# A change to a kernel

A Trainium2 kernel in raw Bass. Each change is traced through the code before it is run; then its result is given, and at the end why.

## The inputs

From the reference program:

~~~python
kernel_name = 'mk_adj_resnorm_d2_adj_r2_602e7c'
_drawn_inputs = setup_inputs
def setup_inputs(seed: int=0):
    np.random.seed(seed)
    _w = jnp.asarray
    def _rec_inputs():
        import jax
        import jax.numpy as jnp
        _gk = jax.random.key(seed)
        x = -0.0002928 + 1 * jax.random.normal(jax.random.fold_in(_gk, 1), (8, 1024, 128), jnp.float32)
        _w = (1.0 + jnp.arange(1024, dtype=jnp.float32)) ** (-0.5)
        _w = _w / _w.mean()
        _pij = jnp.clip(0.0078125 * _w[:, None] * _w[None, :], 0.0, 1.0)
        _a = jax.random.uniform(jax.random.fold_in(_gk, 2), (8, 1024, 1024)) < _pij
        _a = jnp.logical_or(_a, jnp.swapaxes(_a, -1, -2))
        _a = jnp.logical_or(_a, jnp.eye(1024, dtype=bool))
        _af = _a.astype(jnp.float32)
        _af = _af * jax.random.uniform(jax.random.fold_in(_gk, 3), (8, 1024, 1024), jnp.float32, 0.05, 5.22011)
        adj = _af
        return (x, adj)
    x, adj = _rec_inputs()
    def _L0_gnn_setup():
        import jax, jax.numpy as jnp
        import numpy as np
        NEG_SLOPE = -0.2
        MASK_VAL = -9000000000000000.0
        key = jax.random.key(seed)
        k1, k2, k3, k4 = jax.random.split(key, 4)
        B, N, F, O = (8, 1024, 128, 128)
        x = jax.random.normal(k1, (B, N, F), dtype=jnp.float32)
        adj = jax.random.normal(k2, (B, N, N), dtype=jnp.float32)
        bw = 1.414 * np.sqrt(6.0 / (F + O))
        W_a = jax.random.uniform(k3, (F, O), minval=-bw, maxval=bw, dtype=jnp.float32)
        bb = 1.414 * np.sqrt(6.0 / (1 + O))
        bias = jax.random.uniform(k4, (1, O), minval=-bb, maxval=bb, dtype=jnp.float32)
        return {'x': x, 'adj': adj, 'W_a': W_a, 'bias': bias}
    _L0_gnn_all = _L0_gnn_setup()
    _L0_gnn_in = {k: v for k, v in _L0_gnn_all.items() if k in ('W_a', 'bias')}
    del _L0_gnn_all
    def _L1_gnn_setup():
        import jax, jax.numpy as jnp
        import numpy as np
        key = jax.random.key(seed)
        k1, k2, k3, k4 = jax.random.split(key, 4)
        B, N, F_in, F_out = (8, 1024, 128, 128)
        x = jax.random.normal(k1, (B, N, F_in), dtype=jnp.float32)
        adj = jax.random.uniform(k2, (B, N, N), dtype=jnp.float32)
        stdv = 1.0 / np.sqrt(F_out)
        weight = jax.random.uniform(k3, (F_in, F_out), dtype=jnp.float32, minval=-stdv, maxval=stdv)
        bias = jax.random.uniform(k4, (F_out,), dtype=jnp.float32, minval=-stdv, maxval=stdv)
        return {'x': x, 'adj': adj, 'weight': weight, 'bias': bias}
    _L1_gnn_all = _L1_gnn_setup()
    _L1_gnn_in = {k: v for k, v in _L1_gnn_all.items() if k in ('weight', 'bias')}
    del _L1_gnn_all
    return {'x': x, 'adj': adj, 'L0_gnn_W_a': _L0_gnn_in['W_a'], 'L0_gnn_bias': _L0_gnn_in['bias'], 'L1_gnn_weight': _L1_gnn_in['weight'], 'L1_gnn_bias': _L1_gnn_in['bias']}
def setup_inputs(seed=0):
    import zlib
    import numpy as np
    out = dict(_drawn_inputs(seed))
    spreads = {}
    factors = {'L0_gnn_W_a': 200.0, 'L1_gnn_bias': 7.665}
    for name, (base, spread) in spreads.items():
        noise = np.random.default_rng([zlib.crc32(name.encode()), seed]).standard_normal(out[name].shape)
        drawn = base * np.exp(spread * noise) if base else spread * noise
        out[name] = jnp.asarray(drawn.astype(out[name].dtype))
    for name, factor in factors.items():
        out[name] = (out[name] * factor).astype(out[name].dtype)
    return out
~~~

## The kernel

This version passes the check below. Parts that the changes do not touch are left out, as marked.

~~~python
from contextlib import ExitStack
import concourse.bass as bass
from concourse import mybir
F32 = mybir.dt.float32
F32R = mybir.dt.float32r
BF16 = mybir.dt.bfloat16
ALU = mybir.AluOpType
ACT = mybir.ActivationFunctionType
P = 128
SLOPE = -0.2
MASKED = -2.0 ** 126
TOP = 3.0e38
EPS = 1e-5
OLD, NEXT, OWN = "old", "next", "own"
class Step:
    def __init__(self, j, parity, old=True, next=True, own=True):
        self.j, self.parity, self.old, self.next, self.own = j, parity, old, next, own
class Ring:
    BANKS = 4
    def __init__(self, plan):
        self.plan = plan
        self.first = [item for part, item in plan if part == NEXT]
        self.old = sum(part == OLD for part, _ in plan)
    def place(self, step, item):
        if step is None:
            return self.first.index(item), 0
        has = {OWN: step.own, OLD: step.old, NEXT: step.next}
# ... lines 28 to 32 left out
    def number(self, step, item):
        index, j = self.place(step, item)
        return j * len(self.plan) + index
# ... lines 36 to 40 left out
def gnn_kernel(nc, x, adj, w_a, bias0, weight, bias1, out):
    B, N, F = x.shape
    T = N // P
    HT = T // 2
    HN = N // 2
    QT = T // 4
    QN = N // 4
    CH = 2
    NCH = T // CH
# ... lines 50 to 63 stand in the diff
    with ExitStack() as ctx:
        def sb(name, shape, dt=F32):
            return ctx.enter_context(nc.sbuf_tensor(name, shape, dt))
        def psum(name, shape, dt=F32):
            return ctx.enter_context(nc.psum_tensor(name, shape, dt))
        def sem(name):
            return ctx.enter_context(nc.semaphore(name))
# ... lines 71 to 77 left out
        x_nat = sb("x_nat", [P, 2, T, F])
        x_hi = sb("x_hi", [P, T, F], F32R)
        x_lo = sb("x_lo", [P, T, F], F32R)
        xp_t = sb("xp_t", [P, T, P])
        xp = sb("xp", [P, T, F])
# ... lines 83 to 87 left out
        u_t = sb("u_t", [P, HN])
# ... lines 89 to 119 left out
        const_in = sem("const_in")
        adj_in = [sem(f"adj_in{c}") for c in range(NCH)]
        x_in = [sem(f"x_in{g}") for g in range(2)]
        out_done = [sem(f"out_done{g}") for g in range(2)]
        setup = sem("setup")
        ring_full, hi_ready = sem("ring_full"), sem("hi_ready")
        bank_free = [sem(f"bank_free{b}") for b in range(Ring.BANKS)]
        score_full = sem("score_full")
        relu_ready = sem("relu_ready")
        mask_ready = sem("mask_ready")
        lrelu_ready = sem("lrelu_ready")
        negv_half, negv_ready = sem("negv_half"), sem("negv_ready")
        p_ready = sem("p_ready")
        h_full, ht_ready = sem("h_full"), sem("ht_ready")
        gram_full, gram_ready = sem("gram_full"), sem("gram_ready")
# ... lines 135 to 141 stand in the diff
        stat2_ready, rstd2_ready = sem("stat2_ready"), sem("rstd2_ready")
        out_ready = [sem(f"out_ready{g}") for g in range(2)]
        rmag_ready, xs_ready, xs_split = sem("rmag_ready"), sem("xs_ready"), sem("xs_split")
        rtotal_ready, y_ready = sem("rtotal_ready"), sem("y_ready")
        half_stats1, half_stats2 = sem("half_stats1"), sem("half_stats2")
        eps1_ready, eps2_ready = sem("eps1_ready"), sem("eps2_ready")
        mean_negated, shift_ready = sem("mean_negated"), sem("shift_ready")
        def steps(eng, one_step):
# ... lines 150 to 153 left out
            one_step(Step(B - 1, (B - 1) % 2, next=False))
            one_step(Step(B, B % 2, next=False, own=False))
        met = {"sp": sem("met_sp"), "pool": sem("met_pool"), "dve": sem("met_dve")}
        def hold(eng, name):
            eng.sem_inc(met[name], 1)
        def wait_full(eng, step, item):
            eng.wait_ge(ring_full, ring.number(step, item) + 1)
            return banks[:, ring.bank(step, item)]
        def wait_taken(eng, step, *items, into=None):
            last = {ring.bank(step, item): item for item in items}
            for bank, item in last.items():
                if into is None or bank != ring.bank(step, into):
                    eng.wait_ge(bank_free[bank], ring.turn(step, item) + 1)
        def freed(step, item):
            return bank_free[ring.bank(step, item)]
# ... lines 169 to 174 left out
        def _(sp):
            def load_adj(c, j, parity):
                sp.dma_start(adj_nat[:, parity, c], adj[j, c * CH * P:(c + 1) * CH * P, :]
                             .rearrange("(t p) m -> p t m", p=P)).then_inc(adj_in[c], 16)
            def load_x(g, j, parity):
                sp.dma_start(x_nat[:, parity, g * HT:(g + 1) * HT], x[j, g * HN:(g + 1) * HN, :]
                             .rearrange("(t p) f -> p t f", p=P)).then_inc(x_in[g], 16)
            load_x(0, 0, 0)
            load_x(1, 0, 0)
            sp.dma_start(wa_sb[:], w_a).then_inc(const_in, 16)
            sp.dma_start(w1_sb[:], weight).then_inc(const_in, 16)
            sp.dma_start(b0_sb[:], bias0.broadcast_to([P, F])).then_inc(const_in, 16)
            sp.dma_start(b1_sb[:], bias1.rearrange("(a f) -> a f", a=1).broadcast_to([P, F])).then_inc(const_in, 16)
            for c in range(NCH):
                load_adj(c, 0, 0)
            def one_step(st):
                def next_adj(c):
                    if not st.next:
                        return
                    if st.old:
                        sp.wait_ge(ring_full, ring.number(st, ("adjT", CH * c + CH - 1, 1)) + 1)
                        hold(sp, "sp")
                    sp.wait_ge(mask_ready, st.j * T + (CH * c + 1))
                    hold(sp, "sp")
                    load_adj(c, st.j + 1, 1 - st.parity)
                def store(half):
                    if not st.old:
                        return
                    sp.wait_ge(out_ready[half], st.j)
# ... lines 204 to 217 stand in the diff
                next_adj(NCH - 1)
                store(1)
            steps(sp, one_step)
            for half in range(2):
                sp.wait_ge(out_done[half], 16 * (B + 1))
        @block.tensor
        def _(pe):
            def opened(step, item):
                turn = ring.turn(step, item)
                if step is not None and step.old or turn > 0:
                    pe.wait_ge(bank_free[ring.bank(step, item)], turn)
                return banks[:, ring.bank(step, item)]
            def transposes(dst, tiles):
                for t, tile in enumerate(tiles):
                    mm = pe.transpose(dst[:, t * P:(t + 1) * P], tile, ident[:])
                mm.then_inc(ring_full, 1)
            def prep_xT(step, j, parity, g):
                dst = opened(step, ("xT", g))
                pe.wait_ge(x_in[g], (j + 1) * 16)
                transposes(dst, [x_nat[:, parity, g * HT + t, :] for t in range(HT)])
            def prep_xp(step, g):
                dst = opened(step, ("xp", g))
                wait_taken(pe, step, ("xT", g), into=("xp", g))
                for t in range(HT):
                    mm = pe.matmul(dst[:, t * F:(t + 1) * F], xp_t[:, g * HT + t, :], wa_sb[:], start=True, stop=True)
# ... lines 243 to 250 stand in the diff
            def prep_xpT(step, g):
                dst = opened(step, ("xpT", g))
                wait_taken(pe, step, ("xp", g), into=("xpT", g))
                transposes(dst, [xp[:, g * HT + t, :] for t in range(HT)])
            def prep_y(step, j):
                pe.wait_ge(gram_ready, j + 1)
                for g in range(2):
                    dst = opened(step, ("y", g))
                    wait_taken(pe, step, ("xpT", g), into=("y", g))
                    for t in range(HT):
                        mm = pe.matmul(dst[:, t * F:(t + 1) * F], xp_t[:, g * HT + t, :], gram[:], start=True, stop=True)
                    mm.then_inc(ring_full, 1)
            def prep_xsT(step, j):
                pe.wait_ge(xs_ready, j + 1)
                for g in range(2):
                    transposes(opened(step, ("xsT", g)), [xp[:, g * HT + t, :] for t in range(HT)])
            def transpose_adj(st, i):
                if not st.old:
                    return
                for g in range(2):
                    transposes(opened(st, ("adjT", i, g)),
# ... lines 272 to 285 left out
            def transpose_p(st, i, j):
                pe.wait_ge(p_ready, j * T + i + 1)
                for g in range(2):
                    transposes(opened(st, ("pT", i, g)),
                               [score[:, i % 2, m * P:(m + 1) * P] for m in range(g * HT, (g + 1) * HT)])
# ... lines 291 to 297 left out
            def attend(st, q, j, any_before):
                wait_taken(pe, st, ("pT", q * QT + QT - 1, 0), ("pT", q * QT + QT - 1, 1))
                if any_before:
                    pe.wait_ge(ht_ready, j * 4 + q)
                if q == 0:
                    pe.wait_ge(xlo_ready, j + 1)
                split_product(h_ps, (x_hi, x_lo), (p_hi[:, q % 2], p_lo[:, q % 2])).then_inc(h_full, 1)
            def transpose_h(st, j, q):
                pe.wait_ge(ht_ready, j * 4 + q + 1)
                transposes(opened(st, ("h", q)), [h_t[:, q % 2, t * P:(t + 1) * P] for t in range(QT)])
            def aggregate(st, j, q):
                if q == 0:
                    pe.wait_ge(x1lo_ready, j * 2 + 2)
# ... lines 311 to 318 stand in the diff
                pe.wait_ge(ut_ready, j * 4 + 2 * half + 2)
                for t in range(HT):
                    mm = pe.matmul(dst[:, t * F:(t + 1) * F], u_t[:, t * P:(t + 1) * P], w1_sb[:], start=True, stop=True)
                mm.then_inc(ring_full, 1)
            pe.wait_ge(setup, 3)
            pe.wait_ge(const_in, 64)
            prep_xT(None, 0, 0, 0)
            prep_xT(None, 0, 0, 1)
            prep_xp(None, 0)
            prep_xp(None, 1)
            prep_xpT(None, 0)
            prep_xpT(None, 1)
            prep_gram(None)
            prep_y(None, 0)
            prep_xsT(None, 0)
            def one_step(st):
                j, old, own, next = st.j, st.old, st.own, st.next
                for i in range(T):
                    if own:
# ... lines 338 to 399 stand in the diff
                        transpose_adj(st, 7)
                    if i == 7:
                        if old:
                            project(st, j - 1, 1)
                        if own:
                            attend(st, 2, j, True)
# ... lines 406 to 411 stand in the diff
            def take_hi(step, item, dst):
                src = wait_full(act, step, item)
                nc.scalar.copy(dst, src if item[0] == "xsT" else tiles_of(src, HT)).then_inc(hi_ready, 1)
            def take_p(st, i, j, any_before):
                q = i // QT
                if i % QT == 0 and (any_before or q >= 2):
                    act.wait_ge(h_full, j * 4 + (q - 1))
                for g in range(2):
                    take_hi(st, ("pT", i, g), p_place(p_hi, i, g))
            def take_adj(st, i):
                if not st.old:
                    return
                if i % QT == 0 and i >= HT:
                    act.wait_ge(u_full, (st.j - 1) * 4 + (i // QT - 1))
                for g in range(2):
                    take_hi(st, ("adjT", i, g), p_place(adj_hi, i, g))
            def take_h(j, q):
                act.wait_ge(h_full, j * 4 + (q + 1))
                nc.scalar.copy(h_t[:, q % 2], h_ps).then_inc(ht_ready, 1)
            def take_u(j, q):
                act.wait_ge(u_full, j * 4 + (q + 1))
                nc.scalar.copy(u_t[:, (q % 2) * QN:(q % 2 + 1) * QN], u_ps).then_inc(ut_ready, 1)
            def take_gram(j):
                act.wait_ge(gram_full, j + 1)
                nc.scalar.copy(gram[:], gram_ps).then_inc(gram_ready, 1)
            def prep_xT(step, g):
                take(step, ("xT", g), xp_t[:, g * HT:(g + 1) * HT, :])
            def prep_xp(step, g):
                take(step, ("xp", g), xp[:, g * HT:(g + 1) * HT, :])
            def prep_xpT(step, g):
                take(step, ("xpT", g), xp_t[:, g * HT:(g + 1) * HT, :])
            def prep_xsT(step, parity):
                for g in range(2):
# ... lines 445 to 451 stand in the diff
                for r in range(HT):
                    last = nc.scalar.activation(z[:, r, :], z[:, r, :], ACT.Identity, scale=rstd2[:, r:r + 1],
                                                bias=shift[:, r:r + 1])
                last.then_inc(out_ready[0], 1)
            def high_x1(j, g):
                act.wait_ge(x1_ready, j * 2 + (g + 1))
                tiles = slice(g * HT, (g + 1) * HT)
                nc.scalar.copy(x1_hi[:, tiles], y[:, tiles]).then_inc(x1hi_ready, 1)
# ... lines 460 to 462 left out
            prep_xT(None, 0)
            prep_xT(None, 1)
            prep_xp(None, 0)
            prep_xp(None, 1)
            prep_xpT(None, 0)
            prep_xpT(None, 1)
            take_gram(0)
            prep_xsT(None, 0)
            def one_step(st):
                j, old, own, next = st.j, st.old, st.own, st.next
                def exponentials(i):
                    if own:
                        act.wait_ge(negv_ready, j * T + i + 1)
                        nc.scalar.activation(score[:, i % 2], score[:, i % 2], ACT.Exp, scale=-1.0,
# ... lines 477 to 482 stand in the diff
                            nc.scalar.activation(score[:, i % 2, hf * HN:(hf + 1) * HN], s_ps[:, hf], ACT.Relu,
                                                 scale=SLOPE - 1.0).then_inc(relu_ready, 1)
# ... lines 485 to 560 stand in the diff
                            take_p(st, 6, j, old)
                        exponentials(i)
                        if old:
                            store_norm(j - 1)
                        if own:
                            take_h(j, 2)
            steps(act, one_step)
        @block.gpsimd
        def _(pool):
# ... lines 570 to 575 left out
            def scale_xp(step, j):
                wait_taken(pool, step, ("y", 1))
                nc.gpsimd.tensor_tensor(rmag[:], magsq[:], neg_half[:], ALU.pow).then_inc(rmag_ready, 1)
                pool.wait_ge(rmag_ready, j + 1)
                nc.gpsimd.tensor_tensor(xp[:], xp[:], rmag[:].unsqueeze(2).broadcast_to([P, T, F]), ALU.mult
                                        ).then_inc(xs_ready, 1)
            def inverse_std(layer, j, g):
# ... lines 583 to 585 left out
                tiles = slice(g * HT, (g + 1) * HT)
                pool.wait_ge(stat_ready, j * 2 + (g + 1))
                hold(pool, "pool")
# ... lines 589 to 599 left out
            def low_x(j, parity):
                pool.wait_ge(xhi_ready, j + 1)
                nc.gpsimd.tensor_tensor(x_lo[:], x_nat[:, parity], x_hi[:].bitcast(F32), ALU.subtract
                                        ).then_inc(xlo_ready, 1)
            def low_x1(j, g):
                pool.wait_ge(x1hi_ready, j * 2 + (g + 1))
                tiles = slice(g * HT, (g + 1) * HT)
                nc.gpsimd.tensor_tensor(x1_lo[:, tiles], y[:, tiles], x1_hi[:, tiles].bitcast(F32), ALU.subtract
                                        ).then_inc(x1lo_ready, 1)
            def start_z(j, g):
                pool.wait_ge(out_done[g], (j + 1) * 16)
                hold(pool, "pool")
                tiles = slice(g * HT, (g + 1) * HT)
                nc.gpsimd.tensor_tensor(z[:, tiles], y[:, tiles], b1_sb[:].unsqueeze(1).broadcast_to([P, HT, F]),
                                        ALU.add).then_inc(z_ready, 1)
            scale_xp(None, 0)
            def one_step(st):
                j = st.j
                for i in range(T):
                    if st.own:
                        pool.wait_ge(mask_ready, j * T + i + 1)
                        for hf in range(2):
                            pool.wait_ge(relu_ready, j * (2 * T) + (2 * i + hf + 1))
# ... lines 623 to 643 stand in the diff
                        inverse_std(1, j - 1, 1)
            steps(pool, one_step)
        @block.vector
        def _(dve):
            def row_mask(j, parity, i):
                if i % CH == 0:
                    dve.wait_ge(adj_in[i // CH], (j + 1) * 16)
                nc.vector.tensor_scalar(maskadd[:, i % 2], adj_nat[:, parity, i // CH, i % CH], 0.0, MASKED,
                                        ALU.is_le, ALU.mult).then_inc(mask_ready, 1)
            def negate_and_max(st, i):
                low = (neg_part[:, i % 2:i % 2 + 1], neg_max[:, st.parity, i:i + 1])
                for hf in range(2):
                    cols = slice(hf * HN, (hf + 1) * HN)
                    dve.wait_ge(lrelu_ready, st.j * (2 * T) + (2 * i + hf + 1))
                    if hf == 1:
                        dve.wait_ge(negv_half, st.j * T + (i + 1))
                    hold(dve, "dve")
                    nc.vector.tensor_tensor_reduce(score[:, i % 2, cols], s_ps[:, hf], score[:, i % 2, cols],
                                                   -1.0, (TOP, low[0])[hf], ALU.add, ALU.min, low[hf]
                                                   ).then_inc((negv_half, negv_ready)[hf], 1)
            def take_lo(step, item, hi, lo):
                dve.wait_ge(hi_ready, split.number(step, item) + 1)
                src = banks[:, ring.bank(step, item)]
                if item[0] != "xsT":
                    src = tiles_of(src, HT)
                nc.vector.tensor_tensor(lo, src, hi.bitcast(F32), ALU.subtract).then_inc(freed(step, item), 1)
            def take_p(st, i):
                for g in range(2):
                    take_lo(st, ("pT", i, g), p_place(p_hi, i, g), p_place(p_lo, i, g))
            def take_adj(st, i):
                if st.old:
                    for g in range(2):
                        take_lo(st, ("adjT", i, g), p_place(adj_hi, i, g), p_place(adj_lo, i, g))
            def norm_squares(step):
                for g in range(2):
                    if g == 1:
                        wait_taken(dve, step, ("y", 0))
                        hold(dve, "dve")
                    src = wait_full(dve, step, ("y", g))
                    for t in range(HT):
                        r = g * HT + t
                        last = nc.vector.tensor_tensor_reduce(exp_h[:, t, :], src[:, t * F:(t + 1) * F], xp[:, r, :],
                                                              1.0, 0.0, ALU.mult, ALU.add, magsq[:, r:r + 1])
                    last.then_inc(freed(step, ("y", g)), 1)
            def split_xsT(step, parity):
                for g in range(2):
                    cols = slice(g * HN, (g + 1) * HN)
                    take_lo(step, ("xsT", g), xs_hi[:, parity, cols], xs_lo[:, parity, cols])
                wait_taken(dve, step, ("xsT", 1))
                dve.sem_inc(xs_split, 1)
            def statistics(src, mean_var, g, j, raw, done):
                tiles = range(g * HT, (g + 1) * HT)
                for r in tiles:
# ... lines 697 to 699 left out
                hold(dve, "dve")
                for r in tiles:
                    last = nc.vector.bn_aggr(mean_var[:, r, :], stats[:, r, :])
                last.then_inc(done, 1)
            def finish_attention(st, j, q, parity):
                dve.wait_ge(p_ready, j * T + (q + 1) * QT)
                tiles = slice(q * QT, (q + 1) * QT)
                nc.vector.reciprocal(rtotal[:, tiles], total[:, parity, tiles]).then_inc(rtotal_ready, 1)
                src = wait_full(dve, st, ("h", q))
                dve.wait_ge(rtotal_ready, j * 4 + (q + 1))
                for t in range(QT):
                    r = q * QT + t
# ... lines 712 to 722 stand in the diff
            def statistics0(j, g):
                dve.wait_ge(y_ready, j * 2 + (g + 1))
# ... lines 725 to 731 left out
            def finish_layer1(st, j, half):
                src = wait_full(dve, st, ("w", half))
                dve.wait_ge(z_ready, j * 2 + (half + 1))
                zh = z[:, half * HT:(half + 1) * HT, :]
                nc.vector.tensor_tensor(zh, tiles_of(src, HT), zh, ALU.add).then_inc(freed(st, ("w", half)), 1)
# ... lines 737 to 748 left out
            norm_squares(None)
            row_mask(0, 0, 0)
            split_xsT(None, 0)
            def one_step(st):
                j, old, own, next = st.j, st.old, st.own, st.next
                for i in range(T):
                    if i == 0:
                        if old:
                            take_p(st, T - 1)
                        if own:
                            negate_and_max(st, i)
# ... lines 760 to 767 stand in the diff
                        if own:
                            take_p(st, 0)
                            negate_and_max(st, i)
# ... lines 771 to 816 stand in the diff
                        take_adj(st, 7)
                        if old:
                            statistics1(st, j - 1, 0)
# ... lines 820 to 828 stand in the diff
                            statistics1(st, j - 1, 1)
                        if next:
                            row_mask(j + 1, 1 - st.parity, 0)
# ... lines 832 to 853 left out
~~~

## The check

Each version is built for the chip and then run in the instruction-level simulator with its race detector on. The run must end, and the outputs must be finite and agree with the reference within bounds. A version can fail by a data race, a semaphore race, a deadlock, NaN or inf, wrong values, a read of memory that it has not written, or a refusal by the build. The simulator fills memory that was never written with NaN and refuses most reads of bytes that still belong to an earlier tile.

## Change 1, to the kernel above

~~~diff
--- before.py
+++ after.py
@@ -50,14 +50,14 @@
     def halves(part, name, *which):
         return [(part, (name,) + which + (g,)) for g in range(2)]
     plan = (
-        halves(OLD, "pT", T - 1) + [(OLD, ("h", 2))] + halves(OLD, "adjT", 0)
-        + [(OLD, ("h", 3))] + halves(OWN, "pT", 0) + halves(OLD, "adjT", 1)
-        + halves(OWN, "pT", 1) + halves(OLD, "adjT", 2) + [(NEXT, ("xT", 0))]
-        + [(NEXT, ("xT", 1)), (NEXT, ("xp", 0))] + halves(OWN, "pT", 2) + halves(OLD, "adjT", 3) + [(NEXT, ("xp", 1))]
-        + [(OWN, ("h", 0))] + halves(OWN, "pT", 3) + halves(NEXT, "xpT") + halves(OLD, "adjT", 4)
-        + [(OLD, ("w", 0))] + halves(OWN, "pT", 4) + halves(NEXT, "y") + halves(OLD, "adjT", 5)
-        + [(OWN, ("h", 1))] + halves(OWN, "pT", 5) + halves(OLD, "adjT", 6) + halves(OLD, "adjT", 7)
-        + halves(NEXT, "xsT") + halves(OWN, "pT", 6) + [(OLD, ("w", 1))]
+        halves(OLD, "pT", T - 1) + [(OLD, ("h", 2))] + halves(NEXT, "xT")
+        + [(OLD, ("h", 3))] + halves(OWN, "pT", 0) + halves(NEXT, "xp")
+        + halves(OWN, "pT", 1) + halves(NEXT, "xpT") + halves(OLD, "adjT", 0)
+        + halves(OWN, "pT", 2) + halves(NEXT, "y") + halves(OLD, "adjT", 1)
+        + [(OWN, ("h", 0))] + halves(OWN, "pT", 3) + halves(OLD, "adjT", 2) + halves(OLD, "adjT", 3)
+        + halves(OWN, "pT", 4) + halves(NEXT, "xsT") + halves(OLD, "adjT", 4) + halves(OLD, "adjT", 5)
+        + [(OLD, ("w", 0)), (OWN, ("h", 1))] + halves(OWN, "pT", 5) + halves(OLD, "adjT", 6) + halves(OLD, "adjT", 7)
+        + halves(OWN, "pT", 6) + [(OLD, ("w", 1))]
     )
     ring = Ring(plan)
     split = Ring([entry for entry in plan if entry[1][0] in ("pT", "adjT", "xsT")])
@@ -135,7 +135,7 @@
         u_full, ut_ready = sem("u_full"), sem("ut_ready")
         xhi_ready, xlo_ready = sem("xhi_ready"), sem("xlo_ready")
         exph_ready = sem("exph_ready")
-        x_used = sem("x_used")
+        high_added, x_used = sem("high_added"), sem("x_used")
         stat1_ready, rstd1_ready = sem("stat1_ready"), sem("rstd1_ready")
         x1_ready, x1hi_ready, x1lo_ready = sem("x1_ready"), sem("x1hi_ready"), sem("x1lo_ready")
         z_ready = sem("z_ready")
@@ -204,14 +204,6 @@
                     hold(sp, "sp")
                     sp.dma_start(out[st.j - 1, half * HN:(half + 1) * HN, :].rearrange("(t p) f -> p t f", p=P),
                                  z[:, half * HT:(half + 1) * HT]).then_inc(out_done[half], 16)
-                if st.next:
-                    for g in range(2):
-                        if st.old:
-                            sp.wait_ge(x_used, (st.j - 1) * 2 + (g + 1))
-                            hold(sp, "sp")
-                        else:
-                            sp.wait_ge(ring_full, ring.number(None, ("xT", g)) + 1)
-                        load_x(g, st.j + 1, 1 - st.parity)
                 for c in range(NCH - 1):
                     next_adj(c)
                 store(0)
@@ -243,8 +235,6 @@
                 mm.then_inc(ring_full, 1)
             def prep_gram(step):
                 wait_taken(pe, step, ("xp", 0), ("xp", 1))
-                if step is not None and step.old:
-                    pe.wait_ge(ut_ready, (step.j - 1) * 4 + 2)
                 for t in range(T):
                     mm = pe.matmul(gram_ps, xp[:, t, :], xp[:, t, :], start=(t == 0), stop=(t == T - 1))
                 mm.then_inc(gram_full, 1)
@@ -311,8 +301,6 @@
                 wait_taken(pe, st, ("adjT", q * QT + QT - 1, 0), ("adjT", q * QT + QT - 1, 1))
                 if q >= 1:
                     pe.wait_ge(ut_ready, j * 4 + q)
-                if q == 2 and st.next:
-                    pe.wait_ge(gram_ready, j + 3)
                 split_product(u_ps, (x1_hi, x1_lo), (adj_hi[:, q % 2], adj_lo[:, q % 2])).then_inc(u_full, 1)
             def project(st, j, half):
                 dst = opened(st, ("w", half))
@@ -338,62 +326,56 @@
                         scores(st, i, j)
                     if i == 1 and old:
                         transpose_h(st, j - 1, 3)
-                    if i == 3:
-                        if next:
-                            prep_xT(st, j + 1, 1 - st.parity, 1)
-                        if own:
-                            attend(st, 0, j, old)
-                        if next:
-                            prep_xp(st, 0)
                     if i == 4:
                         if old:
-                            aggregate(st, j - 1, 1)
+                            aggregate(st, j - 1, 0)
                         if own:
                             transpose_h(st, j, 0)
                     if i == 5:
+                        if old:
+                            aggregate(st, j - 1, 1)
                         if own:
                             attend(st, 1, j, True)
+                    if i == 6:
                         if old:
                             project(st, j - 1, 0)
-                    if i == 6:
-                        if old:
                             aggregate(st, j - 1, 2)
                         if own:
                             transpose_h(st, j, 1)
-                    if i == 7:
-                        if next:
-                            prep_xsT(st, j + 1)
-                        if old:
-                            aggregate(st, j - 1, 3)
+                    if i == 7 and old:
+                        aggregate(st, j - 1, 3)
                     if own and i > 0:
                         transpose_p(st, i - 1, j)
-                    if i == 0 and old:
-                        transpose_p(st, T - 1, j - 1)
-                        transpose_h(st, j - 1, 2)
+                    if i == 0:
+                        if old:
+                            transpose_p(st, T - 1, j - 1)
+                            transpose_h(st, j - 1, 2)
+                            attend(st, 3, j - 1, True)
+                        if next:
+                            for g in range(2):
+                                prep_xT(st, j + 1, 1 - st.parity, g)
+                    if i == 1 and next:
+                        for g in range(2):
+                            prep_xp(st, g)
+                    if i == 2:
+                        if next:
+                            prep_gram(st)
+                            for g in range(2):
+                                prep_xpT(st, g)
                         transpose_adj(st, 0)
-                        attend(st, 3, j - 1, True)
-                    if i == 1:
+                    if i == 3:
+                        if next:
+                            prep_y(st, j + 1)
                         transpose_adj(st, 1)
-                    if i == 2:
+                        if own:
+                            attend(st, 0, j, old)
+                    if i == 4:
                         transpose_adj(st, 2)
-                        if next:
-                            prep_xT(st, j + 1, 1 - st.parity, 0)
-                    if i == 3:
                         transpose_adj(st, 3)
-                        if old:
-                            aggregate(st, j - 1, 0)
-                        if next:
-                            prep_xp(st, 1)
-                    if i == 4:
-                        if next:
-                            prep_xpT(st, 0)
-                            prep_xpT(st, 1)
+                    if i == 5:
+                        if next:
+                            prep_xsT(st, j + 1)
                         transpose_adj(st, 4)
-                        if next:
-                            prep_gram(st)
-                    if i == 5:
-                        if next:
-                            prep_y(st, j + 1)
                         transpose_adj(st, 5)
                     if i == 6:
                         transpose_adj(st, 6)
@@ -406,6 +388,13 @@
             steps(pe, one_step)
         @block.scalar
         def _(act):
+            def load_x(g, j, parity, any_before):
+                if any_before:
+                    act.wait_ge(xlo_ready, j - 1)
+                else:
+                    act.wait_ge(ring_full, ring.number(None, ("xT", g)) + 1)
+                act.dma_start(x_nat[:, parity, g * HT:(g + 1) * HT], x[j, g * HN:(g + 1) * HN, :]
+                              .rearrange("(t p) f -> p t f", p=P)).then_inc(x_in[g], 16)
             def take(step, item, dst):
                 src = wait_full(act, step, item)
                 nc.scalar.copy(dst, tiles_of(src, HT)).then_inc(freed(step, item), 1)
@@ -445,7 +434,7 @@
                     take_hi(step, ("xsT", g), xs_hi[:, parity, g * HN:(g + 1) * HN])
             def high_x(j, parity, any_before):
                 if any_before:
-                    act.wait_ge(h_full, j * 4)
+                    act.wait_ge(x_used, j * 2)
                 nc.scalar.copy(x_hi[:], x_nat[:, parity]).then_inc(xhi_ready, 1)
             def store_norm(j):
                 act.wait_ge(shift_ready, j + 1)
@@ -477,6 +466,9 @@
                                              bias=neg_max[:, st.parity, i:i + 1],
                                              accum_out=total[:, st.parity, i:i + 1]).then_inc(p_ready, 1)
                 for i in range(T):
+                    if i == 0 and next:
+                        for g in range(2):
+                            load_x(g, j + 1, 1 - st.parity, old)
                     if own:
                         for hf in range(2):
                             act.wait_ge(score_full, j * (2 * T) + (2 * i + hf + 1))
@@ -485,76 +477,72 @@
                     if i == 0:
                         if old:
                             take_p(st, T - 1, j - 1, True)
-                            take_adj(st, 0)
                         exponentials(i)
                         if old:
                             take_h(j - 1, 3)
+                        if next:
+                            for g in range(2):
+                                prep_xT(st, g)
                     if i == 1:
                         if own:
-                            high_x(j, st.parity, old)
                             take_p(st, 0, j, old)
                         if old:
                             exp_of_h(st, 1)
-                            take_adj(st, 1)
+                        if next:
+                            for g in range(2):
+                                prep_xp(st, g)
                         exponentials(i)
                     if i == 2:
                         if own:
+                            high_x(j, st.parity, old)
                             take_p(st, 1, j, old)
-                        take_adj(st, 2)
-                        if next:
-                            prep_xT(st, 0)
                         exponentials(i)
+                        if next:
+                            take_gram(j + 1)
+                            for g in range(2):
+                                prep_xpT(st, g)
+                        take_adj(st, 0)
                         if old:
                             high_x1(j - 1, 0)
                     if i == 3:
+                        if own:
+                            take_p(st, 2, j, old)
                         if old:
                             high_x1(j - 1, 1)
-                        if next:
-                            prep_xT(st, 1)
+                        take_adj(st, 1)
+                        exponentials(i)
                         if own:
                             take_h(j, 0)
-                        if next:
-                            prep_xp(st, 0)
+                    if i == 4:
+                        if old:
+                            take_u(j - 1, 0)
                         exponentials(i)
                         if own:
-                            take_p(st, 2, j, old)
+                            take_p(st, 3, j, old)
+                        take_adj(st, 2)
                         take_adj(st, 3)
-                        if old:
-                            take_u(j - 1, 0)
-                        if next:
-                            prep_xp(st, 1)
-                    if i == 4:
+                    if i == 5:
                         if old:
                             take_u(j - 1, 1)
-                        if own:
-                            take_p(st, 3, j, old)
                         exponentials(i)
-                        if next:
-                            for g in range(2):
-                                prep_xpT(st, g)
+                        if own:
+                            take_h(j, 1)
+                            take_p(st, 4, j, old)
+                        if next:
+                            prep_xsT(st, 1 - st.parity)
                         take_adj(st, 4)
-                    if i == 5:
-                        if next:
-                            take_gram(j + 1)
-                        if own:
-                            take_h(j, 1)
-                        exponentials(i)
-                        if own:
-                            take_p(st, 4, j, old)
                         take_adj(st, 5)
                     if i == 6:
                         if old:
                             take_u(j - 1, 2)
+                        exponentials(i)
                         if own:
                             take_p(st, 5, j, old)
-                        exponentials(i)
                         take_adj(st, 6)
                         if own:
                             exp_of_h(st, 0)
                         take_adj(st, 7)
                     if i == 7:
-                        if next:
-                            prep_xsT(st, 1 - st.parity)
                         if old:
                             take_u(j - 1, 3)
                         if own:
@@ -623,21 +611,23 @@
                             cols = slice(hf * HN, (hf + 1) * HN)
                             nc.gpsimd.tensor_tensor(score[:, i % 2, cols], score[:, i % 2, cols],
                                                     maskadd[:, i % 2, cols], ALU.add).then_inc(lrelu_ready, 1)
-                    if i == 1:
+                    if i == 1 and st.old:
+                        inverse_std(0, j - 1, 0)
+                    if i == 2:
                         if st.own:
                             low_x(j, st.parity)
                         if st.old:
-                            inverse_std(0, j - 1, 0)
-                    if i == 2 and st.old:
-                        inverse_std(0, j - 1, 1)
-                        low_x1(j - 1, 0)
+                            inverse_std(0, j - 1, 1)
+                            low_x1(j - 1, 0)
                     if i == 3 and st.old:
                         low_x1(j - 1, 1)
-                        start_z(j - 1, 0)
-                    if i == 4 and st.old:
+                    if i == 4:
+                        if st.next:
+                            scale_xp(st, j + 1)
+                        if st.old:
+                            start_z(j - 1, 0)
+                    if i == 5 and st.old:
                         start_z(j - 1, 1)
-                    if i == 6 and st.next:
-                        scale_xp(st, j + 1)
                     if i == 7 and st.old:
                         inverse_std(1, j - 1, 0)
                         shift_of_norm(j - 1)
@@ -712,11 +702,14 @@
                     last = nc.vector.scalar_tensor_tensor(y[:, r, :], src[:, t * F:(t + 1) * F], rtotal[:, r:r + 1],
                                                           b0_sb[:], ALU.mult, ALU.add)
                 last.then_inc(freed(st, ("h", q)), 1)
-            def add_residual0(j, g, parity):
+            def add_residual0(j, g):
                 tiles = slice(g * HT, (g + 1) * HT)
                 dve.wait_ge(exph_ready, j * 2 + (g + 1))
-                nc.vector.scalar_tensor_tensor(y[:, tiles], y[:, tiles], 0.0, x_nat[:, parity, tiles], ALU.max, ALU.add
-                                               ).then_inc(x_used, 1)
+                nc.vector.scalar_tensor_tensor(y[:, tiles], y[:, tiles], 0.0, x_hi[:, tiles].bitcast(F32), ALU.max,
+                                               ALU.add).then_inc(high_added, 1)
+                dve.wait_ge(high_added, j * 2 + (g + 1))
+                nc.vector.tensor_tensor(y[:, tiles], y[:, tiles], x_lo[:, tiles].bitcast(F32), ALU.add
+                                        ).then_inc(x_used, 1)
                 dve.wait_ge(x_used, j * 2 + (g + 1))
                 nc.vector.scalar_tensor_tensor(y[:, tiles], exp_h[:], 1.0, y[:, tiles], ALU.min, ALU.add
                                                ).then_inc(y_ready, 1)
@@ -760,8 +753,7 @@
                             row_mask(j, st.parity, i + 1)
                         if old:
                             finish_attention(st, j - 1, 2, 1 - st.parity)
-                            take_adj(st, 0)
-                            add_residual0(j - 1, 0, 1 - st.parity)
+                            add_residual0(j - 1, 0)
                     if i == 1:
                         if old:
                             finish_attention(st, j - 1, 3, 1 - st.parity)
@@ -771,46 +763,51 @@
                             row_mask(j, st.parity, i + 1)
                         if old:
                             statistics0(j - 1, 0)
-                            take_adj(st, 1)
-                            add_residual0(j - 1, 1, 1 - st.parity)
+                            add_residual0(j - 1, 1)
+                    if i == 2:
+                        if old:
                             statistics0(j - 1, 1)
-                    if i == 2:
-                        if own:
-                            row_mask(j, st.parity, i + 1)
+                        if own:
                             take_p(st, 1)
                             negate_and_max(st, i)
-                        take_adj(st, 2)
+                            row_mask(j, st.parity, i + 1)
+                        take_adj(st, 0)
                         if old:
                             layer_norm0(j - 1, 0)
                     if i == 3:
                         if old:
                             layer_norm0(j - 1, 1)
                         if own:
+                            take_p(st, 2)
+                            negate_and_max(st, i)
                             row_mask(j, st.parity, i + 1)
-                            negate_and_max(st, i)
-                            take_p(st, 2)
-                        take_adj(st, 3)
-                    if own and 4 <= i < T - 1:
-                        row_mask(j, st.parity, i + 1)
+                        take_adj(st, 1)
+                        if next:
+                            norm_squares(st)
                     if i == 4:
                         if own:
+                            row_mask(j, st.parity, i + 1)
                             negate_and_max(st, i)
                             finish_attention(st, j, 0, st.parity)
                             take_p(st, 3)
+                        take_adj(st, 2)
+                        take_adj(st, 3)
+                    if i == 5:
+                        if own:
+                            row_mask(j, st.parity, i + 1)
+                            negate_and_max(st, i)
+                            take_p(st, 4)
+                        if next:
+                            split_xsT(st, 1 - st.parity)
                         take_adj(st, 4)
-                    if i == 5:
-                        if own:
+                        take_adj(st, 5)
+                    if i == 6:
+                        if own:
+                            row_mask(j, st.parity, i + 1)
                             negate_and_max(st, i)
                         if old:
                             finish_layer1(st, j - 1, 0)
                         if own:
-                            take_p(st, 4)
-                        take_adj(st, 5)
-                        if next:
-                            norm_squares(st)
-                    if i == 6:
-                        if own:
-                            negate_and_max(st, i)
                             finish_attention(st, j, 1, st.parity)
                             take_p(st, 5)
                         take_adj(st, 6)
@@ -820,9 +817,6 @@
                     if i == 7:
                         if own:
                             negate_and_max(st, i)
-                        if next:
-                            split_xsT(st, 1 - st.parity)
-                        if own:
                             take_p(st, 6)
                         if old:
                             finish_layer1(st, j - 1, 1)
~~~

### Trace

1. The hunks in order.
 - `plan`: the ring items are reordered. The NEXT preparation (xT, xp, xpT, y, xsT) moves earlier and adjT later, over 4 PSUM banks.
 - Semaphore `high_added` is new.
 - SP loses `load_x` and its waits on `x_used` and `ring_full`.
 - `prep_gram` loses a `ut_ready` wait, and `aggregate` loses a `gram_ready` wait.
 - The PE step body is reordered to the new plan.
 - ACT gains `load_x`, an HWDGE DMA into `x_nat` that increments `x_in`.
 - `high_x` waits on `x_used` instead of `h_full` and moves to i=2. The ACT body is reordered.
 - Pool: `low_x` moves to i=2, `scale_xp` from i=6 to i=4, `start_z(.,0)` from i=3 to i=4 and `start_z(.,1)` from i=4 to i=5.
 - DVE: `add_residual0` reads `x_hi` and `x_lo`. `norm_squares` moves from i=5 to i=3, `split_xsT` from i=7 to i=5, and other calls are reordered.

2. Plan against PE order.
 - i=0: pT7, h2, xT. i=1: h3, pT0, xp. i=2: pT1, xpT, adjT0. i=3: pT2, y, adjT1.
 - i=4: h0, pT3, adjT2, adjT3. i=5: pT4, xsT, adjT4, adjT5. i=6: w0, h1, pT5, adjT6, adjT7. i=7: pT6, w1.
 - This is the plan's order item by item. ACT takes the split items in the same order: pT3 before adjT2 and adjT3 at i=4, and pT4, xsT, adjT4, adjT5 at i=5. The numbers agree.

3. `load_x` on ACT. Can it overwrite `x_nat` while someone still reads it?
 - At step j it targets batch j+1 and waits `act.wait_ge(xlo_ready, j - 1)` with argument j+1, so the value needed is j. `low_x(j-1)` gives exactly j.
 - The half overwritten, `1 - st.parity`, held batch j-1. Its readers were PE xT (ACT waited on its `ring_full`), `high_x` on ACT and `low_x`.
 - The residual no longer reads `x_nat`. At step 0 the target half is fresh.
 - The wait is met by Pool at i=2 of step j-1, so it does not block. For `x_in`, batch j's 16 was consumed by PE before xT was taken by ACT, so increments do not mix. This closes.

4. `high_x` and the residual.
 - `act.wait_ge(x_used, j * 2)`: `add_residual0(j-1, 0)` and `(j-1, 1)` give 2j in total, at DVE i=0 and i=1, before ACT's i=2.
 - PE's reads of `x_hi` in `attend(st, 3, j - 1, True)` are covered by `take_h(j - 1, 3)` at ACT i=0, which waits `h_full` for 4j.
 - `low_x` follows `xhi_ready`, so `x_lo` is covered too.
 - In `add_residual0` the y updates are chained by `high_added` at 2j+g+1, then `x_used`. hi + lo restores x. Both operands are fp32 bitcasts in SBUF, legal for VectorE.

5. Removed gram/u waits. Does `prep_gram` at i=2 meet a pending `u_ps` reader?
 - The last `u_ps` use is `aggregate(.., 3)` at i=7 of the previous step. `project(.., 1)` at i=7 waits `ut_ready` for `j*4 + 2*half + 2`, which is four per batch, on PE before the next step.
 - In the other direction, `prep_y` at i=3 waits `gram_ready`, ahead of `aggregate(.., 0)` at i=4. Both directions close.

6. Moved `norm_squares` writes scratch into `exp_h`.
 - At DVE i=3, the last reader, `add_residual0(.,1)`, ran on DVE at i=1. Its `y_ready` was carried on by `statistics0`, which waits for it.
 - The next writer, `exp_of_h(st, 0)` at ACT i=6, comes after ACT's `prep_xsT` at i=5, which depends on the y frees through `scale_xp` and `xs_ready`. Ordered.

7. Deadlock check on the moved waits.
 - Pool i=4 `scale_xp` needs ("y",1) from DVE i=3. DVE i=3 needs Pool's masks for i=3 only.
 - Pool i=2 `low_x1(.,0)` needs ACT's `high_x1` at i=2, after `exponentials(2)`, whose masks Pool adds earlier in the same trip.
 - ACT's `take_gram` needs PE i=2 work that needs only xp taken at ACT i=1.
 - No cycle appears.

8. `start_z` moved. It reads `y[:, tiles]`, for g=0 tiles 0 to 3 (HT=4). The next writer of tiles 0 and 1 is `finish_attention(st, j, 0, st.parity)` at DVE i=4 (QT=2). What orders the read before this write?
 - `finish_attention` waits on `p_ready` (j*8+2), on `ring_full` for ("h",0) and on its own `rtotal_ready`. None of these counts a `start_z`, and `z_ready` is not among them.
 - In the old order `start_z(j - 1, 0)` ran on Pool at i=3, ahead of Pool's `lrelu_ready` additions for i=4. DVE's `negate_and_max(st, 4)` waits for those (j*16+9 and +10) just before `finish_attention`. That carried the order.
 - In the new order Pool at i=4 issues the two mask additions, then `scale_xp`, then `start_z(j - 1, 0)`. The increments that release DVE precede the read.

9. Is there another path from `start_z(j-1, 0)` to DVE at i=4?
 - The ("h",0) transpose on PE needs `ht_ready` from ACT `take_h(j, 0)` at i=3, and `aggregate(.., 0)` before it needs `x1lo_ready` 2j, raised at Pool i=3. Both precede `start_z`.
 - `norm_squares` at DVE i=3 does not wait on Pool's i=4.
 - `z_ready` is next waited on by `finish_layer1(st, j - 1, 0)` at DVE i=6, too late.
 - `hold(pool, "pool")` only increments a `met` semaphore.
 - No printed path exists.

10. First trips. Step 0 has no `old`, so nothing happens there. At step 1, Pool i=4 reads `y[:, 0:4]` of batch 0 after a `pow`, a wait on `rmag_ready` and a whole-`xp` multiply, while DVE after `negate_and_max(4)` writes `y[:, 0]` and `y[:, 1]` for batch 1. The same holds in steps 2 to 7. At step 8 there is no `own`, so the write is absent.

11. The neighbouring move: `start_z(.,1)` at i=5 reads tiles 4 to 7. They are next written by `finish_attention(.., 2)` and `finish_attention(.., 3)` in the following step, after `finish_layer1` has waited on `z_ready` at 2 per batch. Tiles 2 and 3, written at DVE i=6, follow Pool's i=5 and i=6 additions, hence `start_z(.,0)`. Only tiles 0 and 1 are exposed.

12. Weighing. The Trainium skill's architecture page treats engines as independent processors that only semaphores order, so the write after read on `y` between Pool and DVE is unordered in every middle step. The race detector should meet it at step 1. If it escaped, `z` could take batch 1's attention rows in place of layer-0 output. The other moves close, so the forecast is a data race on `y`.

Verdict before the run: it fails with a data race (chance of passing: 6 in 100).

### Result

The version failed with a data race.

~~~text
RaceCondition: Single-core race (core 0)
READ(y) without proper synchronization with prior op WRITE(y) which is DVE instruction #190, but this READ is only synchronized with DVE instructions through #183.
Prior Instruction I-4481 : DVE TensorScalarPtr wait:S[rtotal_ready]>=R[DVE_tmp_4478] out=[dt.float32@y_set:[[1024, 128], [1, 128]]] in=[dt.float32@banks_set+1024:[[2048, 128], [1, 128]], dt.float32@rtotal_set:[[8, 128], [1, 1]], dt.float32@b0_sb_set:[[128, 128], [1, 128]]] op0=AluOpType.mult reverse0=False op1=AluOpType.add reverse1=False apply_transpose=False is_tensor_scalar_addr=False is_scalar_tensor_tensor=True is_tensor_tensor_scan=False negate_second_output=False 
Current Instruction I-3774 :  PL TensorTensor out=[dt.float32@z_set:[[1024, 128], [1, 512]]] in=[dt.float32@y_set:[[1024, 128], [1, 512]], dt.float32@b1_sb_set:[[128, 128], [0, 4], [1, 128]]] op=AluOpType.add  update:S[z_ready]++1
~~~

## Trying a fix

Step 8 found it: DVE #190 (I-4481, `rtotal` times plus `b0_sb`) is `finish_attention` writing `y`; I-3774, updating `z_ready`, is `start_z(j - 1, 0)`, synchronized only through #183. Its move to Pool i=4 is the fault; the read must again precede that trip's `lrelu_ready` increments.

~~~diff
--- before.py
+++ after.py
@@ -622,9 +622,7 @@
                     if i == 3 and st.old:
                         low_x1(j - 1, 1)
-                    if i == 4:
-                        if st.next:
-                            scale_xp(st, j + 1)
-                        if st.old:
-                            start_z(j - 1, 0)
+                        start_z(j - 1, 0)
+                    if i == 4 and st.next:
+                        scale_xp(st, j + 1)
                     if i == 5 and st.old:
                         start_z(j - 1, 1)
~~~

At Pool i=3 the read follows `low_x1(j - 1, 1)`, so `y` is final, and precedes the additions of i=4 that DVE awaits before `finish_attention`. `out_done[0]` comes from a store issued in the step before, so no cycle forms, and `z_ready` counts stay the same. `start_z(j - 1, 1)` at i=5 stays ordered by `finish_layer1`. The remaining risk is a second race or an ordering in left-out lines that this race hid; the moves retraced here close. Chance of passing: 85 in 100.

The patched version passed the check.

The run confirms the read's place: the patch cures the fault on the simulator; the patched version was not run on a chip. It gives up one piece of the change, the move of `start_z(., 0)`. "must again precede" is too strong: a DVE wait on `z_ready` would order the pair too. "a store issued in the step before" fails at step 1; that count must come from left-out lines. "`y` is final" leans on the left-out `layer_norm0`.

## Why change 1 failed

The rule, from the message and from the Trainium skill's architecture page (engines are ordered only by semaphores), is that a write after another engine's compute read needs a wait that counts a compute instruction or a drain of that engine at or after the read. Before the change `lrelu_ready` carried that order, without any wait on `z_ready` in `finish_attention`. A chip is exposed too: `z` could take the next batch's rows.

The trace in hindsight. The forecast was right, by the right cause: steps 8 and 9 decided it.

Step 10 is partly false: "The same holds in steps 2 to 7" includes a `scale_xp` ahead of the read, but `scale_xp` needs `st.next`, which is off at step 7. The race remains there, with `start_z` directly after the mask additions.

Step 7's "DVE i=3 needs Pool's masks for i=3 only" is unproven, since `layer_norm0`, called there, is left out and may wait on Pool's inverse deviation. Its "needs only xp taken at ACT i=1" is too narrow: on PE at i=2 `transpose_p(st, i - 1, j)` stands ahead of `prep_gram(st)` and waits on `p_ready` and on freed banks. Step 1's "SP loses `load_x`" is too broad: the loads inside the steps leave SP, but `load_x(0, 0, 0)` and `load_x(1, 0, 0)` stay there. Step 5 takes the sharing of `gram_ps` and `u_ps` from removed waits; their placement is left out.

The patched version keeps the other moves and passes, which settles for the simulator that they neither deadlock nor race.

To carry over. When a compute instruction's read on one engine moves later in its queue past an increment that another engine waits on before overwriting the buffer, check that some wait ahead of the overwrite, directly or through other engines' waits, counts a compute instruction or a drain of the reading engine at or after that read.
